# A change to a kernel

A Trainium2 kernel in Tile for eight cores. Each change is traced through the code before it is run; then its result is given, and at the end why.

## The inputs

From the reference program:

~~~python
kernel_name = 'mk_cond_resid_d2_seqx_r2_c85c95'
~~~

The reference program's inputs, by name, type and shape, before any split over the cores:

~~~text
x: bfloat16 [8, 512, 512]
cond_1024: bfloat16 [8, 512]
L0_cond_base_layer: bfloat16 [512, 512]
L0_cond_w1: bfloat16 [512, 512]
L0_cond_b1: bfloat16 [512]
L0_cond_w2: bfloat16 [512, 8192]
L0_cond_b2: bfloat16 [8192]
L0_cond_ln_g: bfloat16 [512]
L0_cond_ln_b: bfloat16 [512]
L1_cond_router_W: bfloat16 [1024, 8]
L1_cond_router_bias: bfloat16 [8]
L1_cond_w1: bfloat16 [512, 1024]
L1_cond_w3: bfloat16 [512, 1024]
L1_cond_w2: bfloat16 [1024, 512]
L1_cond_W1e: bfloat16 [8, 512, 512]
L1_cond_W2e: bfloat16 [8, 512, 512]
~~~

## The kernel

This version passes the check below.

~~~python
import concourse.bass as bass
from concourse import mybir
from concourse.masks import make_identity
from concourse.kernels.custom_comms.mesh import (
    tile_mesh_allgather_device,
    tile_mesh_einops_device,
)
BF = mybir.dt.bfloat16
F32 = mybir.dt.float32
ACT = mybir.ActivationFunctionType
ALU = mybir.AluOpType
AX = mybir.AxisListType
ALL = ("core_a", "core_b", "hbm")
GROUPS = [list(range(8))]
P = 128
C = 512
NE = 8
def input_shard_spec():
    return {
        "x": (ALL, None, None),
        "L0_cond_w2": (None, ALL),
        "L0_cond_b2": (ALL,),
    }
def kernel(tc, ins, outs):
    nc = tc.nc
    out = outs[0]
    from contextlib import ExitStack
    with ExitStack() as st:
        wp = st.enter_context(tc.tile_pool(name="w", bufs=1))
        kp = st.enter_context(tc.tile_pool(name="k", bufs=1))
        sp = st.enter_context(tc.tile_pool(name="s", bufs=2))
        psum = bass.MemoryType.PSUM
        psx = st.enter_context(tc.tile_pool(name="psx", bufs=4, space=psum))
        psa = st.enter_context(tc.tile_pool(name="psa", bufs=2, space=psum))
        pid = nc.vector.partition_id()
        cond = kp.tile([8, C], BF, name="cond")
        nc.sync.dma_start(cond[:], ins["cond_1024"][:, :])
        lng = kp.tile([P, 4], BF, name="lng")
        lnb = kp.tile([P, 4], BF, name="lnb")
        b1 = kp.tile([P, 4], BF, name="b1")
        nc.scalar.dma_start(lng[:], ins["L0_cond_ln_g"][:].rearrange("(p k) -> p k", k=4))
        nc.scalar.dma_start(lnb[:], ins["L0_cond_ln_b"][:].rearrange("(p k) -> p k", k=4))
        nc.scalar.dma_start(b1[:], ins["L0_cond_b1"][:].rearrange("(p k) -> p k", k=4))
        w1c = wp.tile([P, 4, C], BF, name="w1c")
        nc.sync.dma_start(w1c[:], ins["L0_cond_w1"][:, :].rearrange("(p k) i -> p k i", k=4))
        w2c = wp.tile([P, 4, 1024], BF, name="w2c")
        nc.sync.dma_start(w2c[:], ins["L0_cond_w2"][:, :].rearrange("(p k) i -> p k i", k=4))
        b2c = kp.tile([8, 1024], BF, name="b2c")
        nc.scalar.dma_start(b2c[:], ins["L0_cond_b2"][:].partition_broadcast(8))
        x_tok = kp.tile([P, 4, C], BF, name="x_tok")
        nc.sync.dma_start(x_tok[:], ins["x"][0].rearrange("(a p) c -> p a c", p=P))
        base = wp.tile([P, 4, C], BF, name="base")
        nc.sync.dma_start(base[:], ins["L0_cond_base_layer"][:, :].rearrange("(a p) c -> p a c", p=P))
        rW = wp.tile([P, 8, NE], BF, name="rW")
        nc.scalar.dma_start(rW[:], ins["L1_cond_router_W"][:, :].rearrange("(a p) e -> p a e", p=P))
        rb = kp.tile([P, NE], BF, name="rb")
        nc.scalar.dma_start(rb[:], ins["L1_cond_router_bias"][:].partition_broadcast(P))
        w1 = wp.tile([P, 4, 1024], BF, name="w1")
        w3 = wp.tile([P, 4, 1024], BF, name="w3")
        w2 = wp.tile([P, 8, C], BF, name="w2")
        nc.sync.dma_start(w1[:], ins["L1_cond_w1"][:, :].rearrange("(a p) e -> p a e", p=P))
        nc.sync.dma_start(w3[:], ins["L1_cond_w3"][:, :].rearrange("(a p) e -> p a e", p=P))
        nc.sync.dma_start(w2[:], ins["L1_cond_w2"][:, :].rearrange("(a p) e -> p a e", p=P))
        W1e, W2e = [], []
        for e in range(NE):
            t1 = wp.tile([P, 4, C], BF, name=f"W1e{e}")
            nc.sync.dma_start(t1[:], ins["L1_cond_W1e"][e].rearrange("(a p) h -> p a h", p=P))
            t2 = wp.tile([P, 4, C], BF, name=f"W2e{e}")
            nc.sync.dma_start(t2[:], ins["L1_cond_W2e"][e].rearrange("(a p) h -> p a h", p=P))
            W1e.append(t1)
            W2e.append(t2)
        ident = kp.tile([P, P], BF, name="ident")
        make_identity(nc, ident[:])
        ident2 = kp.tile([P, P], BF, name="ident2")
        nc.vector.tensor_scalar(ident2[:], ident[:], 2.0, None, op0=ALU.mult)
        st6 = kp.tile([8, 6], F32, name="st6")
        nc.vector.bn_stats(st6[:], cond[:])
        mv = kp.tile([8, 2], F32, name="mv")
        nc.vector.bn_aggr(mv[:], st6[:])
        rstd = kp.tile([8, 1], F32, name="rstd")
        vareps = kp.tile([8, 1], F32, name="vareps")
        mhalf = kp.tile([8, 1], F32, name="mhalf")
        nc.gpsimd.memset(mhalf[:], -0.5)
        nc.vector.tensor_scalar(vareps[:], mv[:, 1:2], 1e-5, None, op0=ALU.add)
        nc.gpsimd.tensor_tensor(rstd[:], vareps[:], mhalf[:], op=ALU.pow)
        ln = kp.tile([8, C], BF, name="ln")
        nc.vector.tensor_scalar(ln[:], cond[:], mv[:, 0:1], rstd[:], op0=ALU.subtract, op1=ALU.mult)
        pt = psa.tile([P, 4, 8], BF, name="pt", tag="psA")
        for k in range(4):
            nc.tensor.transpose(pt[:, k, :], ln[:, k::4], ident[0:8, 0:8])
        aeT = kp.tile([P, 4, 8], BF, name="aeT")
        lngf = kp.tile([P, 4], F32, name="lngf")
        lnbf = kp.tile([P, 4], F32, name="lnbf")
        b1f = kp.tile([P, 4], F32, name="b1f")
        nc.vector.tensor_copy(lngf[:], lng[:])
        nc.vector.tensor_copy(lnbf[:], lnb[:])
        nc.vector.tensor_copy(b1f[:], b1[:])
        for k in range(4):
            nc.vector.tensor_scalar(aeT[:, k, :], pt[:, k, :], lngf[:, k : k + 1], lnbf[:, k : k + 1],
                                    op0=ALU.mult, op1=ALU.add)
        ph = psa.tile([P, 4, 8], F32, name="ph", tag="psB")
        for i in range(4):
            for k in range(4):
                nc.tensor.matmul(ph[:, i, :], lhsT=w1c[:, k, i::4], rhs=aeT[:, k, :], start=k == 0, stop=k == 3)
        hT = kp.tile([P, 4, 8], BF, name="hT")
        for i in range(4):
            nc.scalar.activation(hT[:, i, :], ph[:, i, :], ACT.Gelu, bias=b1f[:, i : i + 1])
        mine = kp.tile([8, 1024], BF, name="mine")
        for n in range(2):
            px = psa.tile([8, C], F32, name="px", tag="psA")
            for i in range(4):
                nc.tensor.matmul(px[:], lhsT=hT[:, i, :], rhs=w2c[:, i, n * C : (n + 1) * C], start=i == 0, stop=i == 3)
            nc.vector.tensor_add(mine[:, n * C : (n + 1) * C], px[:], b2c[:, n * C : (n + 1) * C])
        xw = kp.tile([8, 1024], BF, name="xw")
        tile_mesh_einops_device(tc, xw[:], mine[:], rearrange="R S c -> S R c", replica_groups=GROUPS)
        ptc = psa.tile([P, 4, 8], BF, name="ptc", tag="psB")
        for k in range(4):
            nc.tensor.transpose(ptc[:, k, :], cond[:, k * P : (k + 1) * P], ident[0:8, 0:8])
        condT = kp.tile([P, 4, 8], BF, name="condT")
        nc.vector.tensor_copy(condT[:], ptc[:])
        condB = kp.tile([P, 4, P], BF, name="condB")
        nc.vector.tensor_copy(condB[:], condT[:, :, bass.ds(pid, 1)].to_broadcast([P, 4, P]))
        xT = kp.tile([P, 4, C], BF, name="xT")
        for k in range(4):
            ptx = psa.tile([P, C], BF, name="ptx", tag="psA")
            for a in range(4):
                nc.tensor.transpose(ptx[:, a * P : (a + 1) * P], x_tok[:, a, k * P : (k + 1) * P], ident[:])
            if k % 2:
                nc.scalar.copy(xT[:, k, :], ptx[:])
            else:
                nc.vector.tensor_copy(xT[:, k, :], ptx[:])
        px1 = []
        for j in range(4):
            t = psx.tile([P, C], F32, name="px1", tag="psx")
            for k in range(4):
                nc.tensor.matmul(t[:], lhsT=base[:, k, j * P : (j + 1) * P], rhs=xT[:, k, :], start=k == 0, stop=False)
            nc.tensor.matmul(t[:], lhsT=ident2[:], rhs=xT[:, j, :], start=False, stop=False)
            px1.append(t)
        pab = psa.tile([P, 8, 8], BF, name="pab", tag="psA")
        for r in range(8):
            nc.tensor.transpose(pab[:, r, :], xw[:, r::8], ident[0:8, 0:8])
        ab = kp.tile([P, 8, 8], BF, name="ab")
        nc.vector.tensor_copy(ab[:], pab[:].rearrange("p r s -> p s r"))
        pu = psa.tile([8, C], F32, name="pu", tag="psB")
        for s in range(4):
            nc.tensor.matmul(pu[:], lhsT=ab[:, s, :], rhs=xT[:, s, :], start=s == 0, stop=s == 3)
        pbT = psa.tile([8, 4, P], BF, name="pbT", tag="psA")
        for s in range(4):
            nc.tensor.transpose(pbT[:, s, :], ab[:, 4 + s, :], ident[:])
        bT = kp.tile([8, 4, P], BF, name="bT")
        nc.vector.tensor_copy(bT[:], pbT[:])
        uT = kp.tile([8, C], BF, name="uT")
        nc.vector.tensor_copy(uT[:], pu[:])
        x1T = kp.tile([P, 4, C], BF, name="x1T")
        for j in range(4):
            nc.tensor.matmul(px1[j][:], lhsT=bT[:, j, :], rhs=uT[:], start=False, stop=True)
            if j % 2:
                nc.scalar.copy(x1T[:, j, :], px1[j][:])
            else:
                nc.vector.tensor_copy(x1T[:, j, :], px1[j][:])
        x1 = kp.tile([P, 4, C], BF, name="x1")
        for a in range(4):
            ptx = psa.tile([P, C], BF, name="ptx1", tag="psA")
            for k in range(4):
                nc.tensor.transpose(ptx[:, k * P : (k + 1) * P], x1T[:, k, a * P : (a + 1) * P], ident[:])
            if a % 2:
                nc.scalar.copy(x1[:, a, :], ptx[:])
            else:
                nc.vector.tensor_copy(x1[:, a, :], ptx[:])
        pl = psa.tile([P, 4, NE], F32, name="pl", tag="psB")
        for a in range(4):
            for k in range(4):
                nc.tensor.matmul(pl[:, a, :], lhsT=x1T[:, k, a * P : (a + 1) * P], rhs=rW[:, k, :], start=k == 0, stop=False)
            for k in range(4):
                nc.tensor.matmul(pl[:, a, :], lhsT=condB[:, k, :], rhs=rW[:, 4 + k, :], start=False, stop=k == 3)
        sg = kp.tile([P, 4, NE], F32, name="sg")
        nc.scalar.activation(sg[:], pl[:], ACT.Sigmoid)
        bc = lambda ap: ap.unsqueeze(2).to_broadcast([P, 4, NE])
        rb4 = rb[:].unsqueeze(1).to_broadcast([P, 4, NE])
        iow = kp.tile([P, NE], F32, name="iow")
        for e in range(NE):
            nc.gpsimd.memset(iow[:, e : e + 1], float(NE - e))
        iow4 = iow[:].unsqueeze(1).to_broadcast([P, 4, NE])
        sel = kp.tile([P, 4, NE], F32, name="sel")
        nc.vector.tensor_tensor(sel[:], sg[:], rb4, op=ALU.add)
        masks, sv = [], []
        for i in range(2):
            m = kp.tile([P, 4], F32, name=f"m{i}")
            nc.vector.tensor_reduce(m[:], sel[:], axis=AX.X, op=ALU.max)
            eq = kp.tile([P, 4, NE], F32, name=f"eq{i}")
            nc.vector.tensor_tensor(eq[:], sel[:], bc(m[:]), op=ALU.is_equal)
            nc.vector.tensor_tensor(eq[:], eq[:], iow4, op=ALU.mult)
            nc.vector.tensor_reduce(m[:], eq[:], axis=AX.X, op=ALU.max)
            mk = kp.tile([P, 4, NE], F32, name=f"mk{i}")
            nc.vector.tensor_tensor(mk[:], eq[:], bc(m[:]), op=ALU.is_equal)
            if i == 0:
                nc.vector.scalar_tensor_tensor(sel[:], mk[:], -1e30, sel[:], op0=ALU.mult, op1=ALU.add)
            v = kp.tile([P, 4], F32, name=f"v{i}")
            nc.vector.tensor_tensor(eq[:], mk[:], sg[:], op=ALU.mult)
            nc.vector.tensor_reduce(v[:], eq[:], axis=AX.X, op=ALU.add)
            masks.append(mk)
            sv.append(v)
        den = kp.tile([P, 4], F32, name="den")
        ok = kp.tile([P, 4], F32, name="ok")
        rec = kp.tile([P, 4], F32, name="rec")
        nc.vector.tensor_tensor(den[:], sv[0][:], sv[1][:], op=ALU.add)
        nc.vector.tensor_scalar(ok[:], den[:], 1e-9, None, op0=ALU.is_gt)
        nc.vector.tensor_scalar(den[:], den[:], 1e-9, None, op0=ALU.add)
        nc.vector.reciprocal(rec[:], den[:])
        gs = []
        for i in range(2):
            g = kp.tile([P, 4], F32, name=f"g{i}")
            nc.vector.tensor_tensor(g[:], sv[i][:], rec[:], op=ALU.mult)
            nc.vector.scalar_tensor_tensor(g[:], g[:], -0.5, ok[:], op0=ALU.add, op1=ALU.mult)
            nc.vector.tensor_scalar(g[:], g[:], 0.5, None, op0=ALU.add)
            gs.append(g)
        comb = kp.tile([P, 4, NE], F32, name="comb")
        tmp = kp.tile([P, 4, NE], F32, name="tmp")
        nc.vector.tensor_tensor(comb[:], masks[0][:], bc(gs[0][:]), op=ALU.mult)
        nc.vector.tensor_tensor(tmp[:], masks[1][:], bc(gs[1][:]), op=ALU.mult)
        nc.vector.tensor_tensor(comb[:], comb[:], tmp[:], op=ALU.add)
        g = kp.tile([P, 8, C], BF, name="g")
        for j in range(8):
            pA = psa.tile([P, C], F32, name="pA", tag="psA")
            pB = psa.tile([P, C], F32, name="pB", tag="psB")
            for k in range(4):
                nc.tensor.matmul(pA[:], lhsT=w1[:, k, j * P : (j + 1) * P], rhs=x1T[:, k, :], start=k == 0, stop=k == 3)
            for k in range(4):
                nc.tensor.matmul(pB[:], lhsT=w3[:, k, j * P : (j + 1) * P], rhs=x1T[:, k, :], start=k == 0, stop=k == 3)
            sA = sp.tile([P, C], BF, name="sA")
            nc.scalar.activation(sA[:], pA[:], ACT.Silu)
            nc.vector.tensor_tensor(g[:, j, :], sA[:], pB[:], op=ALU.mult)
        acc = kp.tile([P, 4, C], F32, name="acc")
        for e in range(NE):
            he = sp.tile([P, 4, C], BF, name="he")
            for j in range(4):
                pA = psa.tile([P, C], F32, name="pA2", tag="psA")
                for k in range(4):
                    nc.tensor.matmul(pA[:], lhsT=W1e[e][:, k, j * P : (j + 1) * P], rhs=x1T[:, k, :], start=k == 0, stop=k == 3)
                nc.scalar.activation(he[:, j, :], pA[:], ACT.Gelu)
            for a in range(4):
                pB = psa.tile([P, C], F32, name="pB2", tag="psB")
                for j in range(4):
                    nc.tensor.matmul(pB[:], lhsT=he[:, j, a * P : (a + 1) * P], rhs=W2e[e][:, j, :], start=j == 0, stop=j == 3)
                if e == 0:
                    nc.vector.tensor_scalar(acc[:, a, :], pB[:], comb[:, a, e : e + 1], None, op0=ALU.mult)
                else:
                    nc.vector.scalar_tensor_tensor(acc[:, a, :], pB[:], comb[:, a, e : e + 1], acc[:, a, :], op0=ALU.mult, op1=ALU.add)
        for a in range(4):
            pB = psx.tile([P, C], F32, name="pO", tag="psx")
            for j in range(8):
                nc.tensor.matmul(pB[:], lhsT=g[:, j, a * P : (a + 1) * P], rhs=w2[:, j, :], start=j == 0, stop=j == 7)
            nc.vector.tensor_tensor(acc[:, a, :], pB[:], acc[:, a, :], op=ALU.add)
            o = sp.tile([P, C], BF, name="o")
            nc.vector.scalar_tensor_tensor(o[:], acc[:, a, :], 1.0 / 3.0, x1[:, a, :], op0=ALU.mult, op1=ALU.add)
            every = sp.tile([P, 8, C], BF, name="every")
            tile_mesh_allgather_device(tc, every[:], o[:], "R p f -> S p R f", replica_groups=GROUPS)
            nc.sync.dma_start(
                out[:, a * P : (a + 1) * P, :].rearrange("r p c -> p r c"), every[:])
~~~

## The check

Each version is built for the chip and then run in the instruction-level simulator with its race detector on. The run must end, and the outputs must be finite and agree with the reference within bounds. A version can fail by a data race, a semaphore race, a deadlock, NaN or inf, wrong values, a read of memory that it has not written, or a refusal by the build. The simulator fills memory that was never written with NaN and refuses most reads of bytes that still belong to an earlier tile. Tile gives a tile its slot at its first write; tiles of one tag take their slots in the order in which the code first writes them, while other ready work may be reordered; a deadlock over slots is found when the kernel is built.

## Change 1, to the kernel above

~~~diff
--- before.py
+++ after.py
@@ -7,6 +7,7 @@
 )
 BF = mybir.dt.bfloat16
 F32 = mybir.dt.float32
+I32 = mybir.dt.int32
 ACT = mybir.ActivationFunctionType
 ALU = mybir.AluOpType
 AX = mybir.AxisListType
@@ -30,26 +31,30 @@
         kp = st.enter_context(tc.tile_pool(name="k", bufs=1))
         sp = st.enter_context(tc.tile_pool(name="s", bufs=2))
         psum = bass.MemoryType.PSUM
-        psx = st.enter_context(tc.tile_pool(name="psx", bufs=4, space=psum))
-        psa = st.enter_context(tc.tile_pool(name="psa", bufs=2, space=psum))
+        psA = st.enter_context(tc.tile_pool(name="psA", bufs=2, space=psum))
+        psB = st.enter_context(tc.tile_pool(name="psB", bufs=2, space=psum))
+        psO = st.enter_context(tc.tile_pool(name="psO", bufs=2, space=psum))
+        psT = st.enter_context(tc.tile_pool(name="psT", bufs=2, space=psum))
+        early = ExitStack()
+        ep = early.enter_context(tc.tile_pool(name="early", bufs=1))
         pid = nc.vector.partition_id()
-        cond = kp.tile([8, C], BF, name="cond")
+        cond = ep.tile([8, C], BF, name="cond")
         nc.sync.dma_start(cond[:], ins["cond_1024"][:, :])
-        lng = kp.tile([P, 4], BF, name="lng")
-        lnb = kp.tile([P, 4], BF, name="lnb")
-        b1 = kp.tile([P, 4], BF, name="b1")
+        lng = ep.tile([P, 4], BF, name="lng")
+        lnb = ep.tile([P, 4], BF, name="lnb")
+        b1 = ep.tile([P, 4], BF, name="b1")
         nc.scalar.dma_start(lng[:], ins["L0_cond_ln_g"][:].rearrange("(p k) -> p k", k=4))
         nc.scalar.dma_start(lnb[:], ins["L0_cond_ln_b"][:].rearrange("(p k) -> p k", k=4))
         nc.scalar.dma_start(b1[:], ins["L0_cond_b1"][:].rearrange("(p k) -> p k", k=4))
-        w1c = wp.tile([P, 4, C], BF, name="w1c")
+        w1c = ep.tile([P, 4, C], BF, name="w1c")
         nc.sync.dma_start(w1c[:], ins["L0_cond_w1"][:, :].rearrange("(p k) i -> p k i", k=4))
-        w2c = wp.tile([P, 4, 1024], BF, name="w2c")
+        w2c = ep.tile([P, 4, 1024], BF, name="w2c")
         nc.sync.dma_start(w2c[:], ins["L0_cond_w2"][:, :].rearrange("(p k) i -> p k i", k=4))
-        b2c = kp.tile([8, 1024], BF, name="b2c")
+        b2c = ep.tile([8, 1024], BF, name="b2c")
         nc.scalar.dma_start(b2c[:], ins["L0_cond_b2"][:].partition_broadcast(8))
-        x_tok = kp.tile([P, 4, C], BF, name="x_tok")
+        x_tok = ep.tile([P, 4, C], BF, name="x_tok")
         nc.sync.dma_start(x_tok[:], ins["x"][0].rearrange("(a p) c -> p a c", p=P))
-        base = wp.tile([P, 4, C], BF, name="base")
+        base = ep.tile([P, 4, C], BF, name="base")
         nc.sync.dma_start(base[:], ins["L0_cond_base_layer"][:, :].rearrange("(a p) c -> p a c", p=P))
         rW = wp.tile([P, 8, NE], BF, name="rW")
         nc.scalar.dma_start(rW[:], ins["L1_cond_router_W"][:, :].rearrange("(a p) e -> p a e", p=P))
@@ -73,6 +78,15 @@
         make_identity(nc, ident[:])
         ident2 = kp.tile([P, P], BF, name="ident2")
         nc.vector.tensor_scalar(ident2[:], ident[:], 2.0, None, op0=ALU.mult)
+        ones = kp.tile([P, P], BF, name="ones")
+        nc.gpsimd.memset(ones[:], 1.0)
+        tri = kp.tile([P, P], BF, name="tri")
+        nc.gpsimd.affine_select(out=tri[:], in_=ones[:], compare_op=ALU.is_gt, fill=0.0, base=0,
+                                pattern=[[1, P]], channel_multiplier=-1)
+        ioti = kp.tile([P, C], I32, name="ioti")
+        nc.gpsimd.iota(ioti[:], pattern=[[1, C]], base=0, channel_multiplier=0)
+        iot = kp.tile([P, C], F32, name="iot")
+        nc.gpsimd.tensor_copy(iot[:], ioti[:])
         st6 = kp.tile([8, 6], F32, name="st6")
         nc.vector.bn_stats(st6[:], cond[:])
         mv = kp.tile([8, 2], F32, name="mv")
@@ -83,9 +97,9 @@
         nc.gpsimd.memset(mhalf[:], -0.5)
         nc.vector.tensor_scalar(vareps[:], mv[:, 1:2], 1e-5, None, op0=ALU.add)
         nc.gpsimd.tensor_tensor(rstd[:], vareps[:], mhalf[:], op=ALU.pow)
-        ln = kp.tile([8, C], BF, name="ln")
+        ln = ep.tile([8, C], BF, name="ln")
         nc.vector.tensor_scalar(ln[:], cond[:], mv[:, 0:1], rstd[:], op0=ALU.subtract, op1=ALU.mult)
-        pt = psa.tile([P, 4, 8], BF, name="pt", tag="psA")
+        pt = psT.tile([P, 4, 8], BF, name="pt", tag="t")
         for k in range(4):
             nc.tensor.transpose(pt[:, k, :], ln[:, k::4], ident[0:8, 0:8])
         aeT = kp.tile([P, 4, 8], BF, name="aeT")
@@ -98,31 +112,31 @@
         for k in range(4):
             nc.vector.tensor_scalar(aeT[:, k, :], pt[:, k, :], lngf[:, k : k + 1], lnbf[:, k : k + 1],
                                     op0=ALU.mult, op1=ALU.add)
-        ph = psa.tile([P, 4, 8], F32, name="ph", tag="psB")
+        ph = psT.tile([P, 4, 8], F32, name="ph", tag="t")
         for i in range(4):
             for k in range(4):
                 nc.tensor.matmul(ph[:, i, :], lhsT=w1c[:, k, i::4], rhs=aeT[:, k, :], start=k == 0, stop=k == 3)
         hT = kp.tile([P, 4, 8], BF, name="hT")
         for i in range(4):
             nc.scalar.activation(hT[:, i, :], ph[:, i, :], ACT.Gelu, bias=b1f[:, i : i + 1])
-        mine = kp.tile([8, 1024], BF, name="mine")
+        mine = ep.tile([8, 1024], BF, name="mine")
         for n in range(2):
-            px = psa.tile([8, C], F32, name="px", tag="psA")
+            px = psT.tile([8, C], F32, name="px", tag="t")
             for i in range(4):
                 nc.tensor.matmul(px[:], lhsT=hT[:, i, :], rhs=w2c[:, i, n * C : (n + 1) * C], start=i == 0, stop=i == 3)
             nc.vector.tensor_add(mine[:, n * C : (n + 1) * C], px[:], b2c[:, n * C : (n + 1) * C])
-        xw = kp.tile([8, 1024], BF, name="xw")
+        xw = ep.tile([8, 1024], BF, name="xw")
         tile_mesh_einops_device(tc, xw[:], mine[:], rearrange="R S c -> S R c", replica_groups=GROUPS)
-        ptc = psa.tile([P, 4, 8], BF, name="ptc", tag="psB")
+        ptc = psT.tile([P, 4, 8], BF, name="ptc", tag="t")
         for k in range(4):
             nc.tensor.transpose(ptc[:, k, :], cond[:, k * P : (k + 1) * P], ident[0:8, 0:8])
         condT = kp.tile([P, 4, 8], BF, name="condT")
         nc.vector.tensor_copy(condT[:], ptc[:])
         condB = kp.tile([P, 4, P], BF, name="condB")
         nc.vector.tensor_copy(condB[:], condT[:, :, bass.ds(pid, 1)].to_broadcast([P, 4, P]))
-        xT = kp.tile([P, 4, C], BF, name="xT")
+        xT = ep.tile([P, 4, C], BF, name="xT")
         for k in range(4):
-            ptx = psa.tile([P, C], BF, name="ptx", tag="psA")
+            ptx = psT.tile([P, C], BF, name="ptx", tag="t")
             for a in range(4):
                 nc.tensor.transpose(ptx[:, a * P : (a + 1) * P], x_tok[:, a, k * P : (k + 1) * P], ident[:])
             if k % 2:
@@ -131,20 +145,20 @@
                 nc.vector.tensor_copy(xT[:, k, :], ptx[:])
         px1 = []
         for j in range(4):
-            t = psx.tile([P, C], F32, name="px1", tag="psx")
+            t = (psA if j < 2 else psB).tile([P, C], F32, name="px1", tag="AABB"[j])
             for k in range(4):
                 nc.tensor.matmul(t[:], lhsT=base[:, k, j * P : (j + 1) * P], rhs=xT[:, k, :], start=k == 0, stop=False)
             nc.tensor.matmul(t[:], lhsT=ident2[:], rhs=xT[:, j, :], start=False, stop=False)
             px1.append(t)
-        pab = psa.tile([P, 8, 8], BF, name="pab", tag="psA")
+        pab = psT.tile([P, 8, 8], BF, name="pab", tag="t")
         for r in range(8):
             nc.tensor.transpose(pab[:, r, :], xw[:, r::8], ident[0:8, 0:8])
         ab = kp.tile([P, 8, 8], BF, name="ab")
         nc.vector.tensor_copy(ab[:], pab[:].rearrange("p r s -> p s r"))
-        pu = psa.tile([8, C], F32, name="pu", tag="psB")
+        pu = psT.tile([8, C], F32, name="pu", tag="t")
         for s in range(4):
             nc.tensor.matmul(pu[:], lhsT=ab[:, s, :], rhs=xT[:, s, :], start=s == 0, stop=s == 3)
-        pbT = psa.tile([8, 4, P], BF, name="pbT", tag="psA")
+        pbT = psT.tile([8, 4, P], BF, name="pbT", tag="t")
         for s in range(4):
             nc.tensor.transpose(pbT[:, s, :], ab[:, 4 + s, :], ident[:])
         bT = kp.tile([8, 4, P], BF, name="bT")
@@ -160,14 +174,14 @@
                 nc.vector.tensor_copy(x1T[:, j, :], px1[j][:])
         x1 = kp.tile([P, 4, C], BF, name="x1")
         for a in range(4):
-            ptx = psa.tile([P, C], BF, name="ptx1", tag="psA")
+            ptx = psT.tile([P, C], BF, name="ptx1", tag="t")
             for k in range(4):
                 nc.tensor.transpose(ptx[:, k * P : (k + 1) * P], x1T[:, k, a * P : (a + 1) * P], ident[:])
             if a % 2:
                 nc.scalar.copy(x1[:, a, :], ptx[:])
             else:
                 nc.vector.tensor_copy(x1[:, a, :], ptx[:])
-        pl = psa.tile([P, 4, NE], F32, name="pl", tag="psB")
+        pl = psT.tile([P, 4, NE], F32, name="pl", tag="t")
         for a in range(4):
             for k in range(4):
                 nc.tensor.matmul(pl[:, a, :], lhsT=x1T[:, k, a * P : (a + 1) * P], rhs=rW[:, k, :], start=k == 0, stop=False)
@@ -183,7 +197,8 @@
         iow4 = iow[:].unsqueeze(1).to_broadcast([P, 4, NE])
         sel = kp.tile([P, 4, NE], F32, name="sel")
         nc.vector.tensor_tensor(sel[:], sg[:], rb4, op=ALU.add)
-        masks, sv = [], []
+        mk2 = kp.tile([P, 2, 4, NE], F32, name="mk2")
+        sv, wsel = [], []
         for i in range(2):
             m = kp.tile([P, 4], F32, name=f"m{i}")
             nc.vector.tensor_reduce(m[:], sel[:], axis=AX.X, op=ALU.max)
@@ -191,14 +206,14 @@
             nc.vector.tensor_tensor(eq[:], sel[:], bc(m[:]), op=ALU.is_equal)
             nc.vector.tensor_tensor(eq[:], eq[:], iow4, op=ALU.mult)
             nc.vector.tensor_reduce(m[:], eq[:], axis=AX.X, op=ALU.max)
-            mk = kp.tile([P, 4, NE], F32, name=f"mk{i}")
-            nc.vector.tensor_tensor(mk[:], eq[:], bc(m[:]), op=ALU.is_equal)
+            mk = mk2[:, i]
+            wsel.append(m)
+            nc.vector.tensor_tensor(mk, eq[:], bc(m[:]), op=ALU.is_equal)
             if i == 0:
-                nc.vector.scalar_tensor_tensor(sel[:], mk[:], -1e30, sel[:], op0=ALU.mult, op1=ALU.add)
+                nc.vector.scalar_tensor_tensor(sel[:], mk, -1e30, sel[:], op0=ALU.mult, op1=ALU.add)
             v = kp.tile([P, 4], F32, name=f"v{i}")
-            nc.vector.tensor_tensor(eq[:], mk[:], sg[:], op=ALU.mult)
+            nc.vector.tensor_tensor(eq[:], mk, sg[:], op=ALU.mult)
             nc.vector.tensor_reduce(v[:], eq[:], axis=AX.X, op=ALU.add)
-            masks.append(mk)
             sv.append(v)
         den = kp.tile([P, 4], F32, name="den")
         ok = kp.tile([P, 4], F32, name="ok")
@@ -214,15 +229,66 @@
             nc.vector.scalar_tensor_tensor(g[:], g[:], -0.5, ok[:], op0=ALU.add, op1=ALU.mult)
             nc.vector.tensor_scalar(g[:], g[:], 0.5, None, op0=ALU.add)
             gs.append(g)
-        comb = kp.tile([P, 4, NE], F32, name="comb")
-        tmp = kp.tile([P, 4, NE], F32, name="tmp")
-        nc.vector.tensor_tensor(comb[:], masks[0][:], bc(gs[0][:]), op=ALU.mult)
-        nc.vector.tensor_tensor(tmp[:], masks[1][:], bc(gs[1][:]), op=ALU.mult)
-        nc.vector.tensor_tensor(comb[:], comb[:], tmp[:], op=ALU.add)
-        g = kp.tile([P, 8, C], BF, name="g")
+        mcat = kp.tile([P, 4, 2, NE], BF, name="mcat")
+        nc.vector.tensor_tensor(mcat[:, :, 0, :], mk2[:, 0], mk2[:, 1], op=ALU.add)
+        lt = kp.tile([P, 2, 4, NE], F32, name="lt")
+        for i in range(2):
+            nc.vector.tensor_tensor(lt[:, i], iow4, bc(wsel[i][:]), op=ALU.is_lt)
+        nc.vector.tensor_tensor(mcat[:, :, 1, :], lt[:, 0], lt[:, 1], op=ALU.add)
+        pp = psT.tile([P, 4, NE], F32, name="pp", tag="t")
+        for h in range(2):
+            for a in (2 * h, 2 * h + 1):
+                nc.tensor.matmul(pp[:, a, :], lhsT=tri[:], rhs=mcat[:, a, 0, :], start=True, stop=False)
+                if a % 2:
+                    nc.tensor.matmul(pp[:, a, :], lhsT=ones[:], rhs=mcat[:, a - 1, 0, :], start=False, stop=False)
+                nc.tensor.matmul(pp[:, a, :], lhsT=ones[:], rhs=mcat[:, 2 * h, 1, :], start=False, stop=False)
+                nc.tensor.matmul(pp[:, a, :], lhsT=ones[:], rhs=mcat[:, 2 * h + 1, 1, :], start=False, stop=True)
+        pc = psT.tile([1, 2, 2, NE], F32, name="pc", tag="t")
+        for h in range(2):
+            nc.tensor.matmul(pc[:, h], lhsT=ones[:, 0:1], rhs=mcat[:, 2 * h], start=True, stop=False)
+            nc.tensor.matmul(pc[:, h], lhsT=ones[:, 0:1], rhs=mcat[:, 2 * h + 1], start=False, stop=True)
+        row = kp.tile([1, 2, 2, NE], I32, name="row")
+        nc.vector.tensor_scalar(row[:, 0], pc[:, :, 0, :], 1.0, None, op0=ALU.max)
+        nc.vector.tensor_copy(row[:, 1], pc[:, :, 1, :])
+        sm = kp.tile([P, 2, 4, NE], F32, name="sm")
+        for i in range(2):
+            nc.vector.tensor_tensor(sm[:, i], mk2[:, i], pp[:], op=ALU.mult)
+        slot = kp.tile([P, 2, 4], F32, name="slot")
+        nc.vector.tensor_reduce(slot[:], sm[:], axis=AX.X, op=ALU.add)
+        why = "counts and exclusive prefix sums of 256 tokens' two choices: within [1, 256] and [0, 512] by construction"
+        ET = mybir.EngineType
+        flat = row[:].rearrange("p b h e -> p (b h e)")
+        _, cnt = nc.values_load_multi_w_load_instructions(
+            flat[:, 0:16], engines=(ET.PE, ET.Activation), min_val=1, max_val=256,
+            skip_runtime_bounds_check_because=why)
+        _, bas = nc.values_load_multi_w_load_instructions(
+            flat[:, 16:32], engines=(ET.DVE, ET.Activation), min_val=0, max_val=512,
+            skip_runtime_bounds_check_because=why)
+        msp, msa = [], []
+        for q in range(16):
+            msp.append(nc.tensor.move_shape([nc.tensor.shape_register(q)], [[(1, cnt[q])]]))
+            msa.append(nc.scalar.move_shape([nc.scalar.shape_register(q)], [[(1, cnt[q]), (256, 2)]]))
+        nosync = mybir.DependencyInfo(mybir.DependencyClass.NoSync, mybir.DependencyReason.DATA)
+        def after(inst, ms):
+            tc.add_manual_dep(inst.ins, ms.ins.name, nosync, reason="reads the shape register")
+        Pm, Pg = [], []
+        for a in range(4):
+            u = [sp.tile([P, C], BF, name=f"u{i}") for i in range(2)]
+            for i in range(2):
+                nc.vector.tensor_scalar(u[i][:], iot[:], slot[:, i, a : a + 1], gs[i][:, a : a + 1],
+                                        op0=ALU.is_equal, op1=ALU.mult)
+            pg = kp.tile([P, C], BF, name=f"Pg{a}")
+            nc.vector.tensor_tensor(pg[:], u[0][:], u[1][:], op=ALU.add)
+            pm = kp.tile([P, C], BF, name=f"Pm{a}")
+            nc.vector.tensor_scalar(pm[:], pg[:], 0.0, None, op0=ALU.is_gt)
+            Pg.append(pg)
+            Pm.append(pm)
+        early.close()
+        lp = st.enter_context(tc.tile_pool(name="late", bufs=1, reuse_waits="tile"))
+        g = lp.tile([P, 8, C], BF, name="g")
         for j in range(8):
-            pA = psa.tile([P, C], F32, name="pA", tag="psA")
-            pB = psa.tile([P, C], F32, name="pB", tag="psB")
+            pA = psA.tile([P, C], F32, name="pA", tag="A")
+            pB = psB.tile([P, C], F32, name="pB", tag="B")
             for k in range(4):
                 nc.tensor.matmul(pA[:], lhsT=w1[:, k, j * P : (j + 1) * P], rhs=x1T[:, k, :], start=k == 0, stop=k == 3)
             for k in range(4):
@@ -230,30 +296,77 @@
             sA = sp.tile([P, C], BF, name="sA")
             nc.scalar.activation(sA[:], pA[:], ACT.Silu)
             nc.vector.tensor_tensor(g[:, j, :], sA[:], pB[:], op=ALU.mult)
-        acc = kp.tile([P, 4, C], F32, name="acc")
-        for e in range(NE):
-            he = sp.tile([P, 4, C], BF, name="he")
-            for j in range(4):
-                pA = psa.tile([P, C], F32, name="pA2", tag="psA")
-                for k in range(4):
-                    nc.tensor.matmul(pA[:], lhsT=W1e[e][:, k, j * P : (j + 1) * P], rhs=x1T[:, k, :], start=k == 0, stop=k == 3)
-                nc.scalar.activation(he[:, j, :], pA[:], ACT.Gelu)
-            for a in range(4):
-                pB = psa.tile([P, C], F32, name="pB2", tag="psB")
-                for j in range(4):
-                    nc.tensor.matmul(pB[:], lhsT=he[:, j, a * P : (a + 1) * P], rhs=W2e[e][:, j, :], start=j == 0, stop=j == 3)
-                if e == 0:
-                    nc.vector.tensor_scalar(acc[:, a, :], pB[:], comb[:, a, e : e + 1], None, op0=ALU.mult)
-                else:
-                    nc.vector.scalar_tensor_tensor(acc[:, a, :], pB[:], comb[:, a, e : e + 1], acc[:, a, :], op0=ALU.mult, op1=ALU.add)
-        for a in range(4):
-            pB = psx.tile([P, C], F32, name="pO", tag="psx")
-            for j in range(8):
-                nc.tensor.matmul(pB[:], lhsT=g[:, j, a * P : (a + 1) * P], rhs=w2[:, j, :], start=j == 0, stop=j == 7)
-            nc.vector.tensor_tensor(acc[:, a, :], pB[:], acc[:, a, :], op=ALU.add)
+        def finish(a, ps):
             o = sp.tile([P, C], BF, name="o")
-            nc.vector.scalar_tensor_tensor(o[:], acc[:, a, :], 1.0 / 3.0, x1[:, a, :], op0=ALU.mult, op1=ALU.add)
+            nc.vector.scalar_tensor_tensor(o[:], ps[:], 1.0 / 3.0, x1[:, a, :], op0=ALU.mult, op1=ALU.add)
             every = sp.tile([P, 8, C], BF, name="every")
             tile_mesh_allgather_device(tc, every[:], o[:], "R p f -> S p R f", replica_groups=GROUPS)
             nc.sync.dma_start(
                 out[:, a * P : (a + 1) * P, :].rearrange("r p c -> p r c"), every[:])
+        xg = []
+        for h in range(2):
+            t = lp.tile([P, 4, 768], BF, name=f"xg{h}")
+            nc.gpsimd.memset(t[:, :, 512:768], 0.0)
+            for k in range(4):
+                pt2 = psT.tile([P, C], F32, name="pgat", tag="t")
+                for a in (2 * h, 2 * h + 1):
+                    nc.tensor.matmul(pt2[:], lhsT=x1[:, a, k * P : (k + 1) * P], rhs=Pm[a][:], start=a % 2 == 0, stop=a % 2 == 1)
+                if k % 2:
+                    nc.scalar.copy(t[:, k, 0:512], pt2[:])
+                else:
+                    nc.vector.tensor_copy(t[:, k, 0:512], pt2[:])
+            xg.append(t)
+        def shared_down(a):
+            ps = psO.tile([P, C], F32, name="po", tag="o")
+            for j in range(8):
+                nc.tensor.matmul(ps[:], lhsT=g[:, j, a * P : (a + 1) * P], rhs=w2[:, j, :], start=j == 0, stop=False)
+            return ps
+        for h in range(2):
+            po = [shared_down(2 * h), shared_down(2 * h + 1)]
+            yT = [lp.tile([P, 2, 768], BF, name=f"yT{h}{c}") for c in range(2)]
+            for e in range(NE):
+                q = h * NE + e
+                b = bas[q]
+                xe = sp.tile([P, 4, 256], BF, name="xe")
+                nc.vector.tensor_copy(xe[:], xg[h][:, :, bass.ds(b, 256)])
+                he = sp.tile([P, 4, 256], BF, name="he")
+                rp, ra = nc.tensor.shape_register(q), nc.scalar.shape_register(q)
+                for jp in range(2):
+                    ph2 = psA.tile([P, 2, 256], F32, name="ph2", tag="A")
+                    for jj in range(2):
+                        j = 2 * jp + jj
+                        for k in range(4):
+                            after(nc.tensor.matmul(ph2[:, jj, :].shape_from_register(rp), lhsT=W1e[e][:, k, j * P : (j + 1) * P],
+                                             rhs=xe[:, k, :].shape_from_register(rp), start=k == 0, stop=k == 3), msp[q])
+                    after(nc.scalar.activation(he[:, 2 * jp : 2 * jp + 2, :].shape_from_register(ra),
+                                               ph2[:].shape_from_register(ra), ACT.Gelu), msa[q])
+                for cp in range(2):
+                    py = psB.tile([P, 2, 256], F32, name="py", tag="B")
+                    for cc in range(2):
+                        ct = 2 * cp + cc
+                        for j in range(4):
+                            after(nc.tensor.matmul(py[:, cc, :].shape_from_register(rp), lhsT=W2e[e][:, j, ct * P : (ct + 1) * P],
+                                             rhs=he[:, j, :].shape_from_register(rp), start=j == 0, stop=j == 3), msp[q])
+                    if cp:
+                        nc.vector.tensor_copy(yT[cp][:, :, bass.ds(b, 256)], py[:])
+                    else:
+                        nc.scalar.copy(yT[cp][:, :, bass.ds(b, 256)], py[:])
+            GT = kp.tile([P, 4, 2, P], BF, name=f"GT{h}")
+            pgt = psT.tile([P, 4, 2, P], BF, name="pgt", tag="t")
+            for i in range(4):
+                for a in range(2):
+                    nc.tensor.transpose(pgt[:, i, a, :], Pg[2 * h + a][:, i * P : (i + 1) * P], ident[:])
+            nc.scalar.copy(GT[:], pgt[:])
+            y = lp.tile([P, 4, C], BF, name=f"y{h}")
+            for i in range(4):
+                pty = psT.tile([P, C], BF, name="pty", tag="t")
+                for ct in range(4):
+                    nc.tensor.transpose(pty[:, ct * P : (ct + 1) * P], yT[ct // 2][:, ct % 2, i * P : (i + 1) * P], ident[:])
+                if i % 2:
+                    nc.scalar.copy(y[:, i, :], pty[:])
+                else:
+                    nc.vector.tensor_copy(y[:, i, :], pty[:])
+            for a in range(2):
+                for i in range(4):
+                    nc.tensor.matmul(po[a][:], lhsT=GT[:, i, a, :], rhs=y[:, i, :], start=False, stop=i == 3)
+                finish(2 * h + a, po[a])
~~~

### Trace

1. The diff in order.
- Import: adds `I32`.
- Pools: PSUM `psx`/`psa` become `psA`, `psB`, `psO`, `psT`, two slots each. SBUF pool `early` takes the front-end tiles.
- Constants: new `ones`, `tri`, `ioti`, `iot`.
- Front end: PSUM tiles move to tag `t`, and `px1` goes to tags A, A, B, B.
- Router: `mk2` replaces `masks`, and `wsel` keeps the selected weight.
- Routing: new `mcat`, `lt`, `pp`, `pc`, `row`, `slot`, register loads, shape registers, `Pm`, `Pg`.
- Tail: `early.close()`, pool `late`, `finish`, gathered `xg`, experts over a run-time count, `yT`, `GT`, `y`, and accumulation into `po`.

2. PSUM space. Four pools of two slots make eight. `[P, C]` F32 is 512 x 4 = 2048 bytes, one bank. `pgt` is 4 x 2 x 128 x 2 = 2048 bytes. Eight banks exist, so it fits exactly.

3. SBUF space, per partition. Weights: w1, w3, w2 24 KiB, experts 64, rW 0.1. `kp`: x1T and x1 8, Pg and Pm 8, GT 4, iota pair 4, condB 1, identities and masks 1, plus several KiB of small tiles. `sp`: (sA 1 + u 2 + o 1 + every 8 + xe 2 + he 2) x 2 = 32. `late`: g 8 + xg 12 + yT 12 + y 8 = 40, and `early` (about 32) is closed before it. The sum is near 191 KiB against about 208 usable, so the printed tiles have room. Any buffers inside the collectives are not shown.

4. Can tag `t` deadlock on two slots? The first writes run pt, ph, px, px, ptc, four ptx, pab, pu, pbT, four ptx1, pl, pp, pc, then pgat. Each is drained by a copy that needs no later `t` tile. The pair pu and pbT is drained by `uT` and `bT` before ptx1 needs a slot. `pp` drains into `sm` and `pc` into `row`. The `px1` tiles hold A and B until the `x1T` copies, which precede the first `pA`. `po` holds both O slots through one half; the second half's `shared_down` follows both `finish` calls. No cycle appears.

5. Is the prefix right? `affine_select` keeps 1 where i - p > 0, so `tri[p, i]` is one for p < i, and as lhsT it gives token i the count of earlier tokens. For odd a, `ones` adds the preceding tile's count. `wsel` holds 8 - selected, and `iow4 < wsel` means 8 - e < 8 - selected, or e > selected. The summed second plane is therefore the number of choices with a lower expert, which is the base. With bases 0, 60, 130, a token at rank 5 of expert 1 gets slot 65. Entries 0 to 2 are exact in bf16, and the sums are fp32.

6. Does `start=True` at `pp[:, 1]` hurt `pp[:, 0]`? The Trainium skill's PSUM page states that such a matmul clears the written bits of the bank, not its data. The a = 0 group is complete by then in printed order, so its data remain. The same holds for `pc` and the two `jj` groups of `ph2`.

7. Register values. `row` is laid out b, h, e, so `flat[:, 0:16]` is count at h*8 + e and `flat[:, 16:32]` is base. `q = h * NE + e` agrees. Count registers are on PE and Activation, whose instructions use them. Bases are on DVE and Activation, which do the copies with `bass.ds(b, 256)`. The largest base 512 plus 256 is 768, the width of `xg` and `yT`. `move_shape` is on the same engine as its readers, and `after` records the edge. Whether the register and shape-register supply suffices is not shown.

8. Gather. `Pm` is one at each token's two slots, and `pt2` becomes feature by slot. `xg` columns 0:512 come from the copies and 512:768 from the `memset`. Thus `xe` at base b reads 256 written columns, even at b = 512. This read closes on the `memset` line.

9. Expert hidden layer. Take cnt = 60. The `ph2[:, jj, :]` matmuls write columns 0..59. The activation shape `[(1, cnt), (256, 2)]` reads 60 columns of two rows with step 256, just those written, and writes the same of `he`. The second matmuls read `he[:, j, :]` through `rp`, again 60 columns. No unwritten byte is read up to here.

10. Expert output. `py` is a fresh tile of tag B, shape `[P, 2, 256]`, and all its writers are `py[:, cc, :].shape_from_register(rp)`, so for cnt = 60 they write columns 0..59 and 256..315 of the bank. The drain is `nc.scalar.copy(yT[cp][:, :, bass.ds(b, 256)], py[:])` or its Vector twin, with no shape register: it reads all 512 columns. Who wrote columns 60..255 and 316..511 under the name `py`? No line does; there is no memset of `py` and no full-width matmul.

11. What lies there? The slot's preceding tenant was `pB` of the shared expert, `[P, C]` F32, written whole. At q = 0 the first `py` takes a slot from the last `pB` tiles, so the unwritten columns hold finite products of `w3`. From the third `py` on they hold earlier `py` or `pB` data. The fill is therefore not NaN, but the bytes still belong to an earlier tile, which the check refuses to have read.

12. Could every count be 256, making the read covered? A half has 256 tokens with two distinct choices each, 512 choices over eight experts. All eight counts at 256 would need 2048, so at least six experts have a smaller count. The partial write is met on any routing.

13. Would the values have been harmed? For base 0 and count 60 the copy fills `yT` columns 0..255; the next expert, base 60, overwrites 60..315, and so on. The last garbage lies at or past 512, while the transposes read `i * P : (i + 1) * P` with i up to 3, ending at 512. The overlapping writes keep printed order if Tile treats the dynamic slices as overlapping. So the stale numbers never reach an output; the design relies on overwriting them. That answers suspicion of wrong values, but not of the read itself.

14. Remaining places. `GT` is slot by token with gates, `y` is slot by feature, and their product adds to `po` with `start=False` after `shared_down` opened it with `start=True`; the bank is not shared. `finish` computes `po / 3 + x1`, as did the former code. bf16 gates and `y` cost only rounding. `pgt` and `pty` are fully written before their copies.

15. Ranking. The `py[:]` drain reads columns left by another tile on every schedule and for nearly every expert. Nothing earlier fails on the printed lines. The doubt is whether the simulator's ownership follows the run-time count or the static 256-column extent of the matmul output; under the latter it would pass with harmless stale data. The forecast is a refused stale read at the first `yT` copy with a count under 256.

Verdict before the run: it reads memory that it has not written, or goes out of bounds (chance of passing: 35 in 100).

### Result

The version read memory that it had not written, or went out of bounds.

~~~text
concourse.bass_interp.WorkerFailure: Worker process crashed during simulation: 1 (exit code 1), 2 (exit code 1), 3 (exit code 1), 4 (exit code 1), 5 (exit code 1), 6 (exit code 1), 7 (exit code 1), 8 (exit code 1)
Worker 1 raised RuntimeError: Attempt to read data for psum tensor py_948 (id: 52) accessed memory that's potentially conflicting with
- pB_844 (line 291, id: 37)
(The other workers' errors are in this exception's `raised`, and on stderr.)
~~~

## Trying a fix

Steps 10 and 11 found it: the refused tile `py_948` is the drain's operand and `pB_844` the slot's earlier tenant. The columns past the count need a write under `py`. A zero memset supplies it; `ra` cannot, because its row step 256 misfits `yT`'s 768.

~~~diff
--- before.py
+++ after.py
@@ -343,4 +343,5 @@
                 for cp in range(2):
                     py = psB.tile([P, 2, 256], F32, name="py", tag="B")
+                    nc.vector.memset(py[:], 0.0)
                     for cc in range(2):
                         ct = 2 * cp + cc
~~~

The memset owns all 512 columns before the matmuls write their counted part, and `start=True` overwrites there, so the drain reads results and zeros. Later experts overwrite the zero tails below column 512. No space is added, and `ph2` and `he` are read only through their counts. The new first write moves to Vector, yet needs only an older `py` drained. Faults hidden in the later run-time-shaped code, `yT` ordering or the final gathers remain the risk. Chance of passing: 77 in 100.

The patched version passed the check.

The run confirms that a full write of `py` before its matmuls lets the drain pass, though not on a chip. It cures the foreign read and keeps the counted matmuls, at 32 full memsets; surplus columns are still copied. "needs only an older `py` drained" is false: the first two `py` tiles wait for `pB` tiles and their readers. The printed `ph2` and `he` reads need no such mend.

## Why change 1 failed

The deciding rule, that a read of bytes still an earlier tile's is refused, is the checker's. Before the change, `pB2` was written whole before being read.

By the code, only the checker objects, provided that the overlapping copies into `yT[cp]` keep expert order: the leftovers are finite, later experts overwrite surplus columns below 512, and the transposes stop there. No chip run was made.

The trace in hindsight. Step 10 decided it, by setting the register-shaped writes of `py` against its full-width drain; step 11 named the earlier tenant, and step 12 showed that full counts everywhere are impossible. The recounts hold: 60 of 256 columns in each `cc` row of `py`, 512 choices per token half, at least six experts short. The result settles step 15's doubt: ownership did not cover the static 256-column extent. Step 13's condition on dynamic slices is not closed by the slots or by one writing engine per `yT[cp]`: ready work may be reordered, and a later `py` may take the other slot. The patched version still rests on it, and its values passed. Steps 3 and 7 left collective buffers and register supply unseen; the patched version, which keeps both, built and ran.

To carry over. When a matmul's output width becomes a run-time count, check that every fixed-width drain of that PSUM tile reads only columns the tile itself has had written, for example by a shaped read or by a write of the remaining columns before the drain.
